# A change to a kernel

A Trainium2 kernel in raw Bass. Each change is traced through the code before it is run; then its result is given, and at the end why.

## The inputs

The reference program's inputs, by name, type and shape:

~~~text
x: float32 [8, 512, 256]
ctx_1024: float32 [8, 1601, 256]
L0_xattn_Wq: float32 [256, 256]
L0_xattn_bq: float32 [256]
L0_xattn_Wk: float32 [256, 256]
L0_xattn_bk: float32 [256]
L0_xattn_Wv: float32 [256, 256]
L0_xattn_bv: float32 [256]
L0_xattn_Wo: float32 [256, 256]
L0_xattn_bo: float32 [256]
L0_ffn_w_gate: float32 [704, 256]
L0_ffn_w_up: float32 [704, 256]
L0_ffn_w_down: float32 [256, 704]
~~~

## The kernel

This version passes the check below. Parts that the changes do not touch are left out, as marked.

~~~python
import concourse.bass as bass
from concourse import mybir
from contextlib import ExitStack
F32 = mybir.dt.float32
BF16 = mybir.dt.bfloat16
I32 = mybir.dt.int32
ALU = mybir.AluOpType
ACT = mybir.ActivationFunctionType
AX = mybir.AxisListType
B, S, E, T, H, D = 8, 512, 256, 1601, 16, 16
I = 704
NC2 = E // 128
QT = S // 128
NKT = 13
KROWS = [124, 124] + [123] * 11
KOFF = [sum(KROWS[:i]) for i in range(NKT)]
CW = [401, 400, 400, 400]
COFF = [0, 401, 801, 1201]
TP = 1602
HG = 4
NG = H // HG
STEPS = NG * NKT
NB = 16
NF = (I + 127) // 128
FW = [128] * (I // 128) + ([I % 128] if I % 128 else [])
IH = I // 2
WP = 88
WT = I // WP
K_PARTS = [0, 0, 0, 1, 1, 2]
Q_PARTS = [0, 1, 2, 0, 1, 0]
NBLK = len(K_PARTS)
MAXROW = NBLK * D
SCALE = float(D) ** -0.5
TINY = 1e-12
ROUND = 1.5 * 2.0 ** 22
EXPONENT = 0x7F800000
LN_EPS = 1e-5
G_LAST = (NG - 1) * NKT
PVT_LAST = ("pvT", NG - 1, 0)
EARLY = {38: [("ctxT", 0, 0), ("ctxT", 1, 0)], 39: [("xnT", 0, 0), ("xnT", 1, 0)], 40: [("q", 0, 0), ("ctxT", 2, 0)],
         41: [("q", 1, 0), ("ctxT", 3, 0), ("k", 0, 0)], 42: [("ctxT", 4, 0), ("ctxT", 5, 0), ("k", 1, 0)],
         43: [("ctxT", 6, 0), ("k", 2, 0)], 44: [("k", 3, 0)]}
MAX_EARLY = {50: 4, 51: 5}
PE_ORDER = [("pv", 0), ("r", 2), ("v", 0), ("r", 3), PVT_LAST, ("r", 3), ("v", 1), ("attT", 0), ("attT", 1), ("r", 3),
            ("o", 0), ("r", 3), ("o", 1), ("r", 3)] + [("v", j) for j in range(2, 7)] + [("k", c) for c in range(4)] \
    + [("xqT", 0), ("xqT", 1), ("r", 3)] + [("gu", t) for t in range(QT)]
R_PRE = sum(x[1] for x in PE_ORDER if x[0] == "r")
DVE_ORDER = [("r", 5), PVT_LAST, ("r", 6), ("o", 0), ("r", 3), ("o", 1), ("norm", 0)]
DVE_BETWEEN = []
G_SPLITS = NC2 + len(CW)
def ring_jobs(mine):
    jobs = []
    for name, key in (x[:2] for x in PE_ORDER):
        for n, width in ((("gate", 2),) if name == "gu" else ((name, 1),)):
            if n not in ("r", "pv", "pvT") and mine(n, key):
                jobs.append((n, key, width, "F" if n in ("attT", "o", "xqT", "gate") else "P"))
    return jobs
def vector_takes(name, key):
    return name == "o"
A_JOBS = ring_jobs(lambda name, key: not vector_takes(name, key))
D_JOBS = ring_jobs(vector_takes)
class Ring:
    def __init__(self, jobs):
        self.index = {(n, k): i for i, (n, k, _, _) in enumerate(jobs)}
        self.kind = [f for _, _, _, f in jobs]
        self.banks, at = [], 0
        for _, _, w, _ in jobs:
            self.banks.append((0, 1) if w == 2 else (at,))
            at = 0 if w == 2 else 1 - at
        self.n, self.n_p = len(jobs), self.kind.count("P")
    def runs(self, it, i):
        return it.kind == "loop" or self.kind[i] == ("P" if it.kind == "first" else "F")
    def value(self, it, count):
        ran = sum(self.runs(it, i) for i in range(count))
        return ran if it.kind == "first" else it.b(self.n, self.n_p - self.n + ran)
    def done(self, it, name, key):
        return self.value(it, self.index[(name, key)] + 1)
    def free(self, it, name, key):
        i = self.index[(name, key)]
        prior = [j for j in range(i) if set(self.banks[j]) & set(self.banks[i]) and self.runs(it, j)]
        return self.value(it, prior[-1] + 1) if prior else 0
    def all_done(self, it):
        return self.value(it, self.n)
A = Ring(A_JOBS)
DR = Ring(D_JOBS)
class Iteration:
    def __init__(self, kind, i, ahead):
        self.kind, self.i, self.ahead = kind, i, ahead
    def b(self, per, k):
        if isinstance(self.i, int):
            return (self.i + self.ahead) * per + k
        assert self.ahead * per + k > 0
        return self.i * per + (self.ahead * per + k)
    def f(self, per, k):
        return self.b(per, k - per)
R_MAX = HG * QT * len(CW)
R_PER_STEP = 5
NM_LAG = 3
R_MORE = {}
R_EARLY = 16
HQT_AT = (6, 11, 20, 27)
FFN_FRONT = {0: [("max", 0)], 1: [("scales", 0)], 2: [("max", 1)], 3: [("scales", 1)], 4: [("power", 0)], 5: [("magic", 0)],
             16: [("power", 2)], 17: [("magic", 2)], 23: [("power", 3)], 24: [("magic", 3)]}
FFN_BACK = {8: [("power", 1), ("magic", 1)], 12: [("max", 2), ("scales", 2)], 21: [("max", 3), ("scales", 3)]}
HQT = [[("hqT", t, half) for half in range(2)] for t in range(QT)]
def r_plan():
    stream = [("max", g, j) for g in range(NG) for j in range(R_MAX)]
    for g in range(NG):
        stream.insert(min((g + 1) * R_MAX + NM_LAG + g, len(stream)), ("nm", g, 0))
    n0 = R_MAX + 1 + R_EARLY
    before, stream = stream[:n0], stream[n0:]
    steps = []
    for n in range(G_LAST):
        g, kt = divmod(n, NKT)
        k = R_PER_STEP + R_MORE.get(n, 0)
        jobs, stream = stream[:k], stream[k:]
        for _, later, _ in jobs:
            assert n < later * NKT - 1
        if g > 0 and kt == 1:
            jobs.append(("pvT", g - 1, 0))
        steps.append(jobs)
    assert not stream
    return before, steps
R_BEFORE, R_STEPS = r_plan()
for step, count in MAX_EARLY.items():
    EARLY[step], R_BEFORE = EARLY.get(step, []) + R_BEFORE[:count], R_BEFORE[count:]
def ffn_jobs(n):
    jobs = []
    for t, at in enumerate(HQT_AT):
        if n == at:
            jobs += HQT[t]
        if n == at + 1:
            jobs.append(("down", t, 0))
    return jobs
PVT_2 = ("pvT", NG - 2, 0)
EARLY_ALL = [x for n in sorted(EARLY) for x in EARLY[n]]
R_SEQ = {"first": EARLY_ALL + R_BEFORE + [x for s in R_STEPS for x in s],
         "loop": [x for n in range(G_LAST - 1, STEPS) for x in [PVT_2] * (n == G_LAST + 1) + EARLY.get(n, [])]
         + R_BEFORE[:5] + [PVT_LAST] + R_BEFORE[5:] + [x for n, s in enumerate(R_STEPS) for x in s + ffn_jobs(n)],
         "last": [PVT_2, PVT_LAST] + [x for t in range(QT) for x in HQT[t] + [("down", t, 0)]]}
IN_FRONT = {"first": len(EARLY_ALL), "loop": len(EARLY_ALL) + 1, "last": 1}
class RRing:
    def __init__(self):
        self.index = {k: {x: i for i, x in enumerate(seq)} for k, seq in R_SEQ.items()}
        self.shift = {"first": 0, "loop": len(R_SEQ["first"]) % 3, "last": len(R_SEQ["first"]) % 3}
        assert len(R_SEQ["loop"]) % 3 == 0
        for k in ("first", "loop"):
            assert all(x[0] != "hqT" for x in R_SEQ[k][-2:])
    def bank(self, it, job):
        return (self.index[it.kind][job] + self.shift[it.kind]) % 3
    def value(self, it, ran, jobs=lambda x: True):
        n = {k: sum(map(jobs, seq)) for k, seq in R_SEQ.items()}
        return ran if it.kind == "first" else it.b(n["loop"], n["first"] - n["loop"] + ran)
    def full(self, it, job):
        return self.value(it, self.index[it.kind][job] + 1)
    def taken(self, it, job):
        def mine(x):
            return (x[0] == "hqT") == (job[0] == "hqT")
        return self.value(it, sum(map(mine, R_SEQ[it.kind][:self.index[it.kind][job] + 1])), mine)
    def before(self, it, job):
        n = self.index[it.kind][job]
        return R_SEQ[it.kind][n - 3] if n >= 3 else n - 2
RR = RRing()
GU_R = [[2, 1, 2, 1, 2, 1, 2, 2]] * 3 + [[2] * 8]
LINKS_V, LINKS_VF = 35, 41
def xattn_ffn(nc, x, ctx_in, wqT, wkT, wvT, woT, bq, bk, bv, bo, w_gate, w_up, w_down, out, scr_k, scr_q):
    es = ExitStack()
    with es:
        def sb(name, shape, dt=F32):
            return es.enter_context(nc.sbuf_tensor(name, shape, dt))
        def ps(name, shape):
            return es.enter_context(nc.psum_tensor(name, shape, F32))
        def sem(name):
            return es.enter_context(nc.semaphore(name))
        ident = sb("ident", [128, 128])
        wq, wk, wv, wo = (sb(n, [128, NC2, E]) for n in ("wq", "wk", "wv", "wo"))
        one = sb("one", [128, 1])
        bqk, bvc = sb("bqk", [128, 2, NC2]), sb("bvc", [128, NC2])
        bvl, bob = sb("bvl", [128, NC2, 128]), sb("bob", [128, E])
        wguT = sb("wguT", [128, NC2, 2 * I])
        wdT = sb("wdT", [128, NF, E])
        cin = sb("cin", [128, NKT * E])
# ... lines 183 to 187 left out
        qp = sb("qp", [128, NC2, 3, S], BF16)
        kstack = sb("kstack", [MAXROW + 3, H, TP], BF16)
        qstack = sb("qstack", [MAXROW + 3, H, S], BF16)
        vv = sb("vv", [128, NKT, H, D + 1])
        REG = 8 * 402 + 2 * S
        reg = sb("reg", [128, REG])
        prob = reg[:, 0:2 * HG * S].rearrange("p (s h n) -> p s h n", s=2, h=HG)
        hb = sb("hb", [128, 3 * I])
        attTr = reg[:, 3216:3216 + NC2 * S].rearrange("p (c n) -> p c n", c=NC2)
        hqT = cin[:, 0:NF * 128].rearrange("p (f n) -> p f n", f=NF)
        mt = [cin[:, NF * 128 + I * j:NF * 128 + I * (j + 1)] for j in range(2)]
        kx = [(hb if j < 4 else reg)[:, 402 * j:402 * j + 401] for j in range(8)]
        ht = [hb[:, I * j:I * (j + 1)] for j in range(3)] + [cin[:, NF * 128 + 2 * I:NF * 128 + 3 * I]]
        xin = sb("xin", [128, QT, E])
        xb = sb("xb", [128, QT, E])
        x1 = sb("x1", [128, QT, E])
        qx = [x1[:, 2 * j:2 * j + 2, :].rearrange("p t n -> p (t n)") for j in range(2)]
        xq = sb("xq", [128, QT * E])
        xq3 = xq[:, :].rearrange("p (t n) -> p t n", t=QT)
        mx2 = cin[:, 0:QT * E]
        att = sb("att", [128, QT, E])
        rowsT = sb("rowsT", [128, NC2, S])
        pvs = sb("pvs", [128, S])
        st6, mv = sb("st6", [128, QT, 6]), sb("mv", [128, QT, 2])
        ve, hv, rs, tmp4 = (sb(n, [128, QT]) for n in ("ve", "hv", "rs", "tmp4"))
        ax, sx, rx = (sb(n, [128, QT * E // NB]) for n in ("ax", "sx", "rx"))
        ah, sh, rh = (sb(n, [128, QT, I // NB]) for n in ("ah", "sh", "rh"))
        aw, sw, rw = (hb[:, 384 * j:384 * (j + 1)].rearrange("p (u n) -> p u n", u=3) for j in range(3))
        cmx = sb("cmx", [128, 2, HG * QT, len(CW)])
        nmx = sb("nmx", [128, 2, HG * QT])
        nmf, nmr = sb("nmf", [HG * QT, 128]), sb("nmr", [HG * QT, 128])
        nmp = sb("nmp", [HG * QT, 2, 3, 128], BF16)
        rec = sb("rec", [128, QT, HG])
        up = [ctxT[:, I * j:I * (j + 1)] for j in range(2)]
        wraw = [ctxT[0:WP, 0:WT * E], kparts[0:WP, 0:2 * WT * E].bitcast(F32),
                qp[:, :, :, :].rearrange("p m a n -> p (m a n)")[:, 0:2 * NC2 * I].bitcast(F32)]
        wtmp = cin[:, 0:WT * E]
        st = ps("st", [128, 4, S])
        rb = ps("rb", [128, 3, S])
        pvb = ps("pvb", [128, S])
        s_const, s_ones, s_w, s_wraw, s_ctx, s_x = (sem(n) for n in ("s_const", "s_ones", "s_w", "s_wraw", "s_ctx", "s_x"))
        a_full, a_free, d_full, d_free = (sem(n) for n in ("a_full", "a_free", "d_full", "d_free"))
        r_full, r_free, ra_free = sem("r_full"), sem("r_free"), sem("ra_free")
        st_full, exp_done, pv_done, pvs_done = (sem(n) for n in ("st_full", "exp_done", "pv_done", "pvs_done"))
        v_link, vf_link, w_link, g_link = (sem(n) for n in ("v_link", "vf_link", "w_link", "g_link"))
        xn_ready, xb_ready, xq_ready = (sem(n) for n in ("xn_ready", "xb_ready", "xq_ready"))
        split_v, split_g = sem("split_v"), sem("split_g")
        k_scr = [sem("k_scr0"), sem("k_scr1"), sem("k_scr2")]
        q_scr, q_stack = sem("q_scr"), [sem("q_stack0"), sem("q_stack1"), sem("q_stack_rest")]
        k_stack = [sem(f"k_stack{g}") for g in range(NG)]
        nm_row = [sem(f"nm_row{g}") for g in range(NG)]
        nmx_ready, nmp_ready = sem("nmx_ready"), sem("nmp_ready")
# ... lines 240 to 245 left out
        def need(eng, s, value):
            if not isinstance(value, int) or value > 0:
                eng.wait_ge(s, value)
        def iterations(eng, body):
            body(Iteration("first", 0, 0))
            with eng.Fori(0, B - 1) as i:
                body(Iteration("loop", i, 1))
            body(Iteration("last", 0, B))
        def ctx_piece(j, src):
            w = sum(KROWS[2 * j:2 * j + 2])
            return cT[:, :, KOFF[2 * j]:KOFF[2 * j] + w], src.rearrange("p (c n) -> p c n", c=NC2)[:, :, 0:w]
        WJOBS = [("gu", u, c, half) for u in range(2) for c in range(NC2) for half in range(2)] \
            + [("d", p, 0, 0) for p in range(3)]
        NW = len(WJOBS)
        block = es.enter_context(nc.Block())
        @block.sync
        def _(sp):
            def loads(it):
                bi = it.i + it.ahead
                n0 = 2 * KROWS[0]
                sp.dma_start(xin[:, :, :], x[bi, :, :].rearrange("(t p) n -> p t n", p=128)).then_inc(s_x, 16)
                sp.dma_start(ctx_rows[0:KROWS[0], 0:2, :], ctx_in[bi, 0:n0, :].rearrange("(t p) n -> p t n", t=2)).then_inc(s_ctx, 16)
                sp.dma_start(ctx_rows[0:KROWS[2], 2:NKT, :], ctx_in[bi, n0:T, :].rearrange("(t p) n -> p t n", t=NKT - 2)).then_inc(s_ctx, 16)
            def body(it):
                def maxima_in(g, per=it.b):
                    sp.wait_ge(nmp_ready, per(NG, g + 1))
                    for a in range(3):
                        dst = qstack[MAXROW + a:MAXROW + a + 1, HG * g:HG * (g + 1), :]
                        sp.dma_start(dst, nmp[:, g % 2, a, :]).then_inc(nm_row[g], 16)
                if it.kind != "last":
# ... lines 276 to 285 left out
                    def parts_out(m, p0, p1, n0, n1, s):
                        sp.dma_start(scr_k[m * 128 + p0:m * 128 + p1, :, n0:n1], kp[p0:p1, :, n0:n1]).then_inc(s, 16)
                    def q_out(m):
                        sp.wait_ge(split_g, it.b(G_SPLITS, m + 1))
                        sp.dma_start(scr_q[m * 128:(m + 1) * 128, :, :], qp[:, m, :, :]).then_inc(q_scr, 16)
                        sp.wait_ge(q_scr, it.b(32, 16 * (m + 1)))
                    def stack_in(g):
                        src = scr_k.rearrange("(h i) a n -> i h a n", i=D)
                        for blk, a in enumerate(K_PARTS):
                            sp.dma_start(kstack[blk * D:(blk + 1) * D, HG * g:HG * (g + 1), 0:T],
                                         src[:, HG * g:HG * (g + 1), a, :]).then_inc(k_stack[g], 16)
                    def q_in(h0, h1, s):
                        for blk, a in enumerate(Q_PARTS):
                            sp.dma_start(qstack[blk * D:(blk + 1) * D, h0:h1, :],
                                         scr_q.rearrange("(h i) a n -> i h a n", i=D)[:, h0:h1, a, :]).then_inc(s, 16)
# ... lines 301 to 320 left out
                def weights_in():
                    sp.wait_ge(a_full, A.done(it, "v", 6))
                    for u, src in enumerate((w_gate, w_up)):
                        sp.dma_start(wraw[u].rearrange("p (t n) -> p t n", t=WT), src.rearrange("(t p) n -> p t n", p=WP)).then_inc(s_wraw, 16)
                    sp.dma_start(wraw[2].rearrange("p (t n) -> p t n", t=NC2), w_down.rearrange("(t p) n -> p t n", p=128)).then_inc(s_wraw, 16)
                def rows_out(t):
                    sp.wait_ge(r_free, RR.taken(it, ("down", t, 0)))
                    sp.dma_start(out[it.i + (it.ahead - 1), t * 128:(t + 1) * 128, :], x1[:, t, :]).then_inc(s_out, 16)
                if it.kind == "last":
# ... lines 330 to 340 left out
        def _(pe):
            mm = nc.tensor.matmul
            def body(it):
                def a_begin(name, key):
                    need(pe, a_free, A.free(it, name, key))
                    return [st[:, n, :] for n in A.banks[A.index[(name, key)]]]
                def d_begin(name, key):
                    need(pe, d_free, DR.free(it, name, key))
                    return [st[:, 2 + n, :] for n in DR.banks[DR.index[(name, key)]]]
                def rows_T(bank, c, rows):
                    for t in range(QT):
                        last = nc.tensor.transpose(bank[:, t * 128:(t + 1) * 128], rows[:, t, c * 128:(c + 1) * 128], ident[:, :])
                    return last
                def transposed(name, c, rows):
                    bank, = a_begin(name, c)
                    rows_T(bank, c, rows).then_inc(a_full, 1)
                def attT(c):
                    if c == 0:
                        pe.wait_ge(r_free, RR.taken(it, PVT_LAST))
                    transposed("attT", c, att)
                def xqT(c):
                    if c == 0:
                        pe.wait_ge(xq_ready, it.f(1, 1))
                    transposed("xqT", c, xq3)
                def o(p):
                    if p == 0:
                        pe.wait_ge(a_free, A.done(it, "attT", 1))
                    bank, = d_begin("o", p)
                    for t in range(2):
                        rows = slice((2 * p + t) * 128, (2 * p + t + 1) * 128)
                        for c in range(NC2):
                            last = mm(bank[:, t * E:(t + 1) * E], attTr[:, c, rows], wo[:, c, :], start=(t == 0 and c == 0), stop=(c == NC2 - 1), skip_group_check=True)
                    last.then_inc(d_full, 1)
                def early(kind, j, o):
                    if kind == "xnT":
                        if j == 0:
                            pe.wait_ge(xn_ready, it.b(1, 1))
                        return rows_T(o, j, xq3)
                    if kind == "ctxT":
                        if j == 0:
                            pe.wait_ge(s_ctx, it.b(32, 32))
                        for kt in range(2 * j, min(2 * j + 2, NKT)):
                            for c in range(NC2):
                                w = KROWS[kt]
                                off = c * E + KOFF[kt] - KOFF[2 * j]
                                last = nc.tensor.transpose(o[:, off:off + w], ctx_rows[0:w, kt, c * 128:(c + 1) * 128], ident[0:w, 0:w])
                        return last
                    if kind == "q":
                        if j == 0:
                            if it.kind == "first":
                                pe.wait_ge(s_w, 11 * 16)
                            pe.wait_ge(r_free, RR.taken(it, ("xnT", 1, 0)))
                        for c in range(NC2):
                            last = mm(o, wq[:, c, j * 128:(j + 1) * 128], rowsT[:, c, :], start=(c == 0), stop=(c == NC2 - 1))
                        return last
                    w = CW[j]
                    piece = min(n for n in range(7) if (KOFF + [T] * 2)[2 * n + 2] >= COFF[j] + w)
                    pe.wait_ge(r_free, RR.taken(it, ("ctxT", piece, 0)))
                    return k_piece(0, j, o)
                def k_piece(m, n, bank):
                    w = CW[n]
                    for c in range(NC2):
                        last = mm(bank[:, 0:w], wk[:, c, m * 128:(m + 1) * 128], cT[:, c, COFF[n]:COFF[n] + w], start=(c == 0), stop=(c == NC2 - 1))
                    return last
                def k(n):
                    bank, = a_begin("k", n)
                    k_piece(1, n, bank).then_inc(a_full, 1)
                def v_rows(j):
                    if j == 0:
                        pe.wait_ge(r_free, RR.taken(it, ("ctxT", 6, 0)))
                    bank, = a_begin("v", j)
                    for kt in range(2 * j, min(2 * j + 2, NKT)):
                        w = KROWS[kt]
                        for c in range(NC2):
                            last = mm(bank[0:w, (kt % 2) * E:(kt % 2 + 1) * E], cT[:, c, KOFF[kt]:KOFF[kt] + w], wv[:, c, :],
                                      start=(kt % 2 == 0 and c == 0), stop=(c == NC2 - 1), skip_group_check=True)
                    last.then_inc(a_full, 1)
                def gate_up(t, fill):
# ... lines 419 to 421 left out
                    for name, full, first in (("gate", a_full, 0), ("up", up_full, I)):
# ... lines 423 to 430 left out
                        for half in range(2):
                            for c in range(NC2):
                                last = mm(banks[half][:, 0:IH], rowsT[:, c, t * 128:(t + 1) * 128],
                                          wguT[:, c, first + half * IH:first + (half + 1) * IH], start=(c == 0), stop=(c == NC2 - 1))
                                if half == 1 and c == 1:
                                    last.then_inc(full, 1)
                                fill(GU_R[t][n])
                                n += 1
                def r_job(job):
                    kind, g, j = job
                    prior = RR.before(it, job)
                    if isinstance(prior, tuple):
                        pe.wait_ge(ra_free if prior[0] == "hqT" else r_free, RR.taken(it, prior))
                    elif it.kind != "first":
                        pe.wait_ge(r_free, RR.value(it, prior, lambda x: x[0] != "hqT"))
                    o = rb[:, RR.bank(it, job), :]
                    if kind in ("xnT", "ctxT", "q", "k"):
                        last = early(kind, g, o)
                    elif kind == "max":
                        u, n2 = divmod(j, len(CW))
                        hd, t = HG * g + u // QT, u % QT
                        if j == 0:
                            pe.wait_ge(k_stack[g], it.b(NBLK * 16, NBLK * 16))
                            if g < 3:
                                pe.wait_ge(q_stack[g], it.b(NBLK * 16, NBLK * 16))
                        last = mm(o[:, 0:CW[n2]], qstack[0:MAXROW, hd, t * 128:(t + 1) * 128],
                                  kstack[0:MAXROW, hd, COFF[n2]:COFF[n2] + CW[n2]], start=True, stop=True)
                    elif kind == "nm":
                        pe.wait_ge(nmx_ready, it.b(NG, g + 1))
                        last = nc.tensor.transpose(o[0:HG * QT, 0:128], nmx[:, g % 2, :], ident[:, :])
                    elif kind == "hqT":
                        if j == 0 and it.kind == "last":
                            pe.wait_ge(hq_v if g % 2 else hq_ready, g // 2 + 1 if g % 2 else it.f(QT, g // 2 + 1))
                        elif j == 0:
                            pe.wait_ge(hq_ready, it.f(QT, g + 1))
                        for n, f in enumerate(range(4 * j, min(4 * j + 4, NF))):
                            last = nc.tensor.transpose(o[0:FW[f], n * 128:(n + 1) * 128], ht[g][:, f * 128:f * 128 + FW[f]], ident[:, :])
                    elif kind == "down":
                        pe.wait_ge(ra_free, RR.taken(it, ("hqT", g, 1)))
                        for f in range(NF):
                            last = mm(o[:, 0:E], hqT[0:FW[f], f, :], wdT[0:FW[f], f, :], start=(f == 0), stop=(f == NF - 1))
                    else:
                        pe.wait_ge(pvs_done, it.f(NG, g + 1) if g >= NG - 2 else it.b(NG, g + 1))
                        for t in range(QT):
                            last = nc.tensor.transpose(o[:, t * 128:(t + 1) * 128], pvs[:, t * 128:(t + 1) * 128], ident[:, :])
                    last.then_inc(r_full, 1)
                def scores(n, pair, per):
                    g, kt = divmod(n, NKT)
                    job = 2 * n + pair
                    if n == 0:
                        need(pe, a_free, A.all_done(it))
                        need(pe, d_free, DR.all_done(it))
                        if it.kind == "loop":
                            pe.wait_ge(up_free, it.f(QT, QT))
                    else:
# ... lines 486 to 488 left out
                    for h in range(2):
                        hd = HG * g + 2 * pair + h
                        last = mm(st[0:KROWS[kt], 2 * pair + h, :], kstack[:, hd, KOFF[kt]:KOFF[kt] + KROWS[kt]], qstack[:, hd, :], start=True, stop=True)
                    last.then_inc(st_full, 1)
                def weighted(n, per):
                    g, kt = divmod(n, NKT)
                    w = KROWS[kt]
                    if kt == 0:
                        need(pe, pvs_done, per(NG, g))
                    if n == 0:
                        pe.wait_ge(a_free, A.done(it, "v", 6))
                    pe.wait_ge(exp_done, per(2 * STEPS, 2 * n + 2))
                    for h in range(HG):
                        last = mm(pvb[32 * h:32 * h + D + 1, :], vv[0:w, kt, HG * g + h, :], prob[0:w, n % 2, h, :], start=(kt == 0), stop=(kt == NKT - 1))
                    last.then_inc(pv_done, 1)
                def step(n, per, jobs):
                    scores(n, 0, per)
                    for job in jobs[0:2]:
                        r_job(job)
                    scores(n, 1, per)
                    for job in jobs[2:4]:
                        r_job(job)
                    if n:
                        weighted(n - 1, per)
                    for job in jobs[4:]:
                        r_job(job)
                if it.kind == "first":
# ... lines 516 to 519 left out
                    for c in range(NC2):
                        last = mm(st[:, 0, 0:E], bvl[:, c, :], wo[:, c, :], start=(c == 0), stop=(c == NC2 - 1))
                    last.then_inc(bo_full, 1)
                    pe.wait_ge(bo_ready, 1)
                else:
                    for job in EARLY[G_LAST - 1] if it.kind == "loop" else []:
                        r_job(job)
                    for n in range(G_LAST, STEPS):
                        jobs = [PVT_2] if n == G_LAST + 1 else []
                        step(n, it.f, jobs + (EARLY.get(n, []) if it.kind == "loop" else []))
                    pe.wait_ge(exp_done, it.b(2 * STEPS, -1))
                todo = list(R_BEFORE if it.kind != "last" else [])
                def fill(n):
                    for _ in range(min(n, len(todo))):
                        r_job(todo.pop(0))
# ... lines 535 to 586 left out
        def _(act):
            def body(it):
                def a_take(name, key):
                    act.wait_ge(a_full, A.done(it, name, key))
                    return [st[:, n, :] for n in A.banks[A.index[(name, key)]]]
                def take_output(g):
                    if g == NG - 2:
                        act.wait_ge(r_full, RR.value(it, 0))
                    elif g:
                        act.wait_ge(r_full, RR.full(it, ("pvT", g - 1, 0)))
                    elif it.kind != "first":
                        act.wait_ge(r_full, RR.full(it, PVT_LAST))
                    act.wait_ge(pv_done, (it.f if g >= NG - 2 else it.b)(STEPS, NKT * (g + 1)))
                    nc.scalar.copy(pvs[:, :], pvb[:, :]).then_inc(pvs_done, 1)
                def k_take(n):
                    if n == 0:
                        act.wait_ge(k_scr[0], it.b(64, 64))
                        act.wait_ge(k_scr[1], it.b(16, 16))
                    src, = a_take("k", n)
                    w = CW[n]
                    nc.scalar.activation(kx[4 + n][:, 0:w], src[:, 0:w], ACT.Identity, bias=bqk[:, 1, 1:2])
                    nc.scalar.activation(kp[:, 0, COFF[n]:COFF[n] + w], src[:, 0:w], ACT.Identity, bias=bqk[:, 1, 1:2]).then_inc(a_free, 1)
                def v_take(j):
                    src, = a_take("v", j)
                    for kt in range(2 * j, min(2 * j + 2, NKT)):
                        w = KROWS[kt]
                        last = nc.scalar.copy(vv[0:w, kt, :, 0:D], src[0:w, (kt % 2) * E:(kt % 2 + 1) * E].rearrange("p (h d) -> p h d", h=H))
                    last.then_inc(a_free, 1)
                def rows_take(name):
                    def take(c):
                        src, = a_take(name, c)
                        nc.scalar.copy((attTr if name == "attT" else rowsT)[:, c, :], src).then_inc(a_free, 1)
                    return take
                def silu(t):
                    a_take("gate", t)
                    nc.scalar.activation(ht[t].rearrange("p (h n) -> p h n", h=2), st[:, 0:2, 0:IH], ACT.Silu).then_inc(a_free, 1)
                    act.wait_ge(up_full, it.f(QT, t + 1))
                    if t >= 2:
                        act.wait_ge(h_done, it.f(QT, t - 1))
                    nc.scalar.copy(up[t % 2].rearrange("p (h n) -> p h n", h=2), st[:, 2:4, 0:IH]).then_inc(up_free, 1)
                def hqT_take(t):
                    if t:
                        act.wait_ge(r_full, RR.full(it, ("down", t - 1, 0)))
                    for job in HQT[t]:
                        src = rb[:, RR.bank(it, job), :]
                        act.wait_ge(r_full, RR.full(it, job))
                        if job[2] == 0:
                            nc.scalar.copy(hqT[:, 0:4, :], src.rearrange("p (f n) -> p f n", f=4)).then_inc(ra_free, 1)
                        else:
                            nc.scalar.copy(hqT[:, 4, :], src[:, 0:128])
                            nc.scalar.copy(hqT[0:FW[5], 5, :], src[0:FW[5], 128:256]).then_inc(ra_free, 1)
                def exps(n, per):
                    for pair in range(2):
                        act.wait_ge(st_full, per(2 * STEPS, 2 * n + pair + 1))
                        if pair == 0:
                            need(act, pv_done, per(STEPS, n - 1))
                        kt = n % NKT
                        nc.scalar.activation(prob[0:KROWS[kt], n % 2, 2 * pair:2 * pair + 2, :], st[0:KROWS[kt], 2 * pair:2 * pair + 2, :],
                                             ACT.Exp, scale=SCALE).then_inc(exp_done, 1)
# ... lines 646 to 683 left out
        def _(dve):
# ... lines 685 to 687 left out
            def body(it):
                count = {"v": 0, "f": 0, "w": 0}
                def link(ins, which="v"):
                    count[which] += 1
                    s, value = {"v": (v_link, lambda n: it.b(LINKS_V, n)), "f": (vf_link, lambda n: it.f(LINKS_VF, n)),
                                "w": (w_link, lambda n: n)}[which]
                    ins.then_inc(s, 1)
                    dve.wait_ge(s, value(count[which]))
# ... lines 696 to 713 left out
                def block_max(vals, amax, which):
                    link(v.tensor_reduce(amax, vals.rearrange("p (a c) -> p a c", c=NB), op=ALU.max, axis=AX.X, apply_absolute_value=True), which)
                def scales(amax, sc, rc, which):
                    link(v.tensor_scalar(sc, amax, 1.0 / 6.0, TINY, ALU.mult, ALU.max), which)
                    link(v.reciprocal(rc, sc), which)
                    return v.tensor_scalar(rc, rc, 1.0 - 2.0 ** -24, None, ALU.mult)
                def blocks(ap):
                    return ap.rearrange("p (a c) -> p a c", c=NB)
                def over(sc, n):
                    return sc.unsqueeze(2).to_broadcast([sc.shape[0], n, NB])
                def power(vals, m, which):
                    link(v.tensor_scalar(m.bitcast(I32), vals.bitcast(I32), EXPONENT, None, ALU.bitwise_and), which)
                def magic(m):
                    return v.tensor_scalar(m, m, 1.0, ROUND, ALU.max, ALU.mult)
                def quantize(vals, m, amax, sc, rc, which, between=lambda: None):
                    n = vals.shape[-1] // NB
                    block_max(vals, amax, which)
                    link(scales(amax, sc, rc, which), which)
                    between()
                    link(v.tensor_tensor(blocks(vals), blocks(vals), over(rc, n), ALU.mult), which)
                    between()
                    power(vals, m, which)
                    link(magic(m), which)
                    between()
                    link(v.tensor_tensor(vals, vals, m, ALU.add), which)
# ... lines 739 to 742 left out
                def d_take(name, key):
                    dve.wait_ge(d_full, DR.done(it, name, key))
                    return [st[:, 2 + n, :] for n in DR.banks[DR.index[(name, key)]]]
                def split(full, parts, w):
                    link(v.tensor_tensor(full, full, parts[:, 0, 0:w], ALU.subtract))
                    link(v.tensor_copy(parts[:, 1, 0:w], full))
                    v.tensor_tensor(parts[:, 2, 0:w], full, parts[:, 1, 0:w], ALU.subtract).then_inc(split_v, 1)
                def r_job(job):
# ... lines 751 to 753 left out
                    if kind == "xnT":
                        v.tensor_copy(rowsT[:, g, :], src).then_inc(r_free, 1)
                    elif kind == "ctxT":
                        v.tensor_copy(*ctx_piece(g, src)).then_inc(r_free, 1)
                    elif kind == "q":
                        if g == 0:
                            if it.kind == "first":
                                dve.wait_ge(s_w, 11 * 16)
                            need(dve, q_scr, it.b(32, 0))
                        v.tensor_scalar(qx[g], src, bqk[:, 0, g:g + 1], None, ALU.add)
                        v.tensor_scalar(qp[:, g, 0, :], src, bqk[:, 0, g:g + 1], None, ALU.add).then_inc(r_free, 1)
                    elif kind == "k":
                        if g == 0:
                            need(dve, k_scr[2], it.b(16, 0))
                        w = CW[g]
                        full, parts = kx[g][:, 0:w], kp[:, :, COFF[g]:COFF[g] + w]
                        v.tensor_scalar(full, src[:, 0:w], bqk[:, 1, 0:1], None, ALU.add)
                        v.tensor_scalar(parts[:, 0, :], src[:, 0:w], bqk[:, 1, 0:1], None, ALU.add).then_inc(r_free, 1)
                        dve.wait_ge(r_free, RR.taken(it, job))
                        split(full, parts, w)
                    elif kind == "max":
                        u, n2 = divmod(j, len(CW))
                        v.tensor_reduce(cmx[:, g % 2, u, n2:n2 + 1], src[:, 0:CW[n2]], op=ALU.max, axis=AX.X).then_inc(r_free, 1)
                        if j == R_MAX - 1:
                            dve.wait_ge(r_free, RR.taken(it, job))
                            v.tensor_reduce(nmx[:, g % 2, :], cmx[:, g % 2, :, :], op=ALU.max, axis=AX.X, negate=True).then_inc(nmx_ready, 1)
                    elif kind == "nm":
                        if g >= 2:
                            dve.wait_ge(nm_row[g - 2], it.b(48, 48))
                        else:
                            need(dve, nm_row[g + 2], it.b(48, 0))
                        parts = nmp[:, g % 2, :, :]
                        v.tensor_copy(nmf[:, :], src[0:HG * QT, 0:128]).then_inc(r_free, 1)
                        dve.wait_ge(r_free, RR.taken(it, job))
                        link(v.tensor_copy(parts[:, 0, :], nmf[:, :]))
                        link(v.tensor_tensor(nmr[:, :], nmf[:, :], parts[:, 0, :], ALU.subtract))
                        link(v.tensor_copy(parts[:, 1, :], nmr[:, :]))
                        v.tensor_tensor(parts[:, 2, :], nmr[:, :], parts[:, 1, :], ALU.subtract).then_inc(nmp_ready, 1)
                    elif kind == "down":
                        v.tensor_tensor(x1[:, g, :], x1[:, g, :], src[:, 0:E], ALU.add).then_inc(r_free, 1)
                    else:
                        o4 = src.rearrange("p (t h d) -> p t h d", t=QT, h=HG)
                        if job == PVT_2:
                            dve.wait_ge(r_free, RR.value(it, 0, lambda x: x[0] != "hqT"))
                        elif g or it.kind != "first":
                            dve.wait_ge(r_free, RR.taken(it, ("pvT", g - 1, 0) if g else PVT_LAST))
                        link(v.reciprocal(rec[:, :, :], o4[:, :, :, D]), "f" if g >= NG - 2 else "v")
                        v.tensor_tensor(att[:, :, HG * D * g:HG * D * (g + 1)].rearrange("p t (h d) -> p t h d", h=HG), o4[:, :, :, 0:D],
                                        rec[:, :, :].unsqueeze(3).to_broadcast([128, QT, HG, D]), ALU.mult).then_inc(r_free, 1)
                if it.kind != "last":
                    dve.wait_ge(s_x, it.b(16, 16))
                    row_norm(xin, xq3, "v").then_inc(xn_ready, 1)
                for job in R_SEQ[it.kind][:IN_FRONT[it.kind]]:
                    r_job(job)
                todo = list(R_BEFORE if it.kind != "last" else [])
                def take_r(n=1):
                    for _ in range(min(n, len(todo))):
                        r_job(todo.pop(0))
                def residual(p):
                    if p == 0:
                        dve.wait_ge(xb_ready, it.f(1, 1))
                        if it.kind == "loop":
                            dve.wait_ge(split_g, it.b(G_SPLITS, NC2))
                    src, = d_take("o", p)
                    v.tensor_tensor(x1[:, 2 * p:2 * p + 2, :], src.rearrange("p (t n) -> p t n", t=2), xb[:, 2 * p:2 * p + 2, :], ALU.add).then_inc(d_free, 1)
# ... lines 819 to 821 left out
                def step(item):
                    name, key = item[:2] if item else (None, None)
                    if name == "r":
                        take_r(key)
                    elif name == "pvT" and it.kind != "first":
                        r_job(item)
                    elif name == "o" and it.kind != "first":
                        residual(key)
                    elif name == "norm" and it.kind != "first":
                        dve.wait_ge(d_free, DR.done(it, "o", 1))
                        link(row_norm(x1, xq3, "f"), "f")
                for item in DVE_ORDER:
                    step(item)
                between = list(DVE_BETWEEN)
# ... lines 836 to 839 left out
                def h_tile(t):
                    dve.wait_ge(up_free, it.f(QT, t + 1))
                    v.tensor_tensor(ht[t], ht[t], up[t % 2], ALU.mult).then_inc(h_done, 1)
                def ffn_steps(steps):
                    for what, t in steps:
                        if what == "max":
                            dve.wait_ge(h_done, it.f(QT, t + 1))
                            block_max(ht[t], ah[:, t, :], "f")
                        elif what == "scales":
                            scales(ah[:, t, :], sh[:, t, :], rh[:, t, :], "f").then_inc(h_ready, 1)
                        elif what == "power":
                            made = t if it.kind == "loop" else t // 2
                            dve.wait_ge(y_ready, it.f(QT, made + 1))
                            if t >= 2:
                                dve.wait_ge(hq_ready, it.f(QT, t - 1 if it.kind == "loop" else made))
                            power(ht[t], mt[t % 2], "f")
                        else:
                            magic(mt[t % 2]).then_inc(m_ready, 1)
                take_r(len(todo))
                if it.kind != "last":
                    def weight_scales(u):
                        w, p = wraw[u], (WP, WP, 128)[u]
                        k = w.shape[-1] // NB
                        dve.wait_ge(s_wraw, 48)
                        block_max(w, aw[0:p, u, 0:k], "w")
                        scales(aw[0:p, u, 0:k], sw[0:p, u, 0:k], rw[0:p, u, 0:k], "w").then_inc(ws_ready, 1)
                    def weight_powers(u):
                        w, p = wraw[u], (WP, WP, 128)[u]
                        dve.wait_ge(wy_ready, u + 1)
                        if u:
                            dve.wait_ge(wq_done, u)
                        power(w, wtmp[0:p, 0:w.shape[-1]], "w")
                        magic(wtmp[0:p, 0:w.shape[-1]]).then_inc(wm_ready, 1)
                    weight_steps = {5: (weight_scales, 0), 6: (weight_scales, 1), 7: (weight_scales, 2),
                                    10: (weight_powers, 0), 18: (weight_powers, 1), 26: (weight_powers, 2)}
                    for n in range(G_LAST):
                        if it.kind == "first" and n in weight_steps:
                            step, u = weight_steps[n]
                            step(u)
                        if it.kind == "loop":
                            ffn_steps(FFN_FRONT.get(n, []))
                        for job in R_STEPS[n]:
                            r_job(job)
                        if it.kind == "loop":
                            ffn_steps(FFN_BACK.get(n, []))
                            for job in ffn_jobs(n):
                                if job[0] == "down":
                                    r_job(job)
                    if it.kind == "loop":
                        dve.wait_ge(s_out, it.f(QT * 16, QT * 16))
                    assert count["v"] == LINKS_V, count
                else:
                    def whole(t):
                        quantize(ht[t], mt[t % 2], ah[:, t, :], sh[:, t, :], rh[:, t, :], "f").then_inc(hq_v, 1)
                    for t in (0, 1):
                        h_tile(2 * t)
                        ffn_steps([("max", 2 * t), ("scales", 2 * t)])
                        h_tile(2 * t + 1)
                        if t == 0:
                            ffn_steps([("power", 0), ("magic", 0)])
                            dve.wait_ge(h_done, it.f(QT, 2))
                            whole(1)
                    ffn_steps([("power", 2), ("magic", 2)])
                    dve.wait_ge(h_done, it.f(QT, QT))
                    whole(3)
                    for t in range(QT):
                        r_job(("down", t, 0))
                if it.kind == "loop":
                    assert count["f"] == LINKS_VF, count
            iterations(dve, body)
        @block.gpsimd
        def _(pool):
# ... lines 912 to 917 left out
            pool.wait_ge(s_const, 1)
            g_.memset(kstack[MAXROW:MAXROW + 3, :, :].bitcast(F32), 1.0 + 2.0 ** -23 * 0x3F80).then_inc(g_link, 1)
            pool.wait_ge(s_w, 11 * 16)
            pool.wait_ge(g_link, 3)
# ... lines 922 to 924 left out
            def body(it):
                if it.kind != "last":
                    def x_bias():
                        pool.wait_ge(s_x, it.b(16, 16))
                        if it.kind != "first":
                            pool.wait_ge(d_free, DR.done(it, "o", 1))
                        else:
                            pool.wait_ge(bo_ready, 1)
                        g_.tensor_tensor(xb[:, :, :], xin[:, :, :], bob[:, :].unsqueeze(1).to_broadcast([128, QT, E]), ALU.add).then_inc(xb_ready, 1)
                    work = [(m, qx[m], qp[:, m, :, :]) for m in range(NC2)] \
                        + [(n, kx[4 + n][:, 0:w], kp[:, :, COFF[n]:COFF[n] + w]) for n, w in enumerate(CW)]
                    for n, (key, full, parts) in enumerate(work):
                        if n == NC2:
                            x_bias()
                        if n < NC2:
                            pool.wait_ge(r_free, RR.taken(it, ("q", key, 0)))
                        else:
                            pool.wait_ge(a_free, A.done(it, "k", key))
# ... lines 943 to 948 left out
                    def wblocks(ap):
                        return ap.rearrange("p (a c) -> p a c", c=NB)
# ... lines 951 to 963 left out
                    def blocks(ap):
                        return ap.rearrange("p (a c) -> p a c", c=NB)
                    def over(sc):
                        return sc.unsqueeze(2).to_broadcast([128, I // NB, NB])
                    def scaled(t, n):
                        pool.wait_ge(h_ready, it.f(QT, n + 1))
                        g_.tensor_tensor(blocks(ht[t]), blocks(ht[t]), over(rh[:, t, :]), ALU.mult).then_inc(y_ready, 1)
                    def rounded(t, n):
                        y, m = ht[t], mt[t % 2]
                        pool.wait_ge(m_ready, it.f(QT, n + 1))
                        g_.tensor_tensor(y, y, m, ALU.add).then_inc(q_step, 1)
                        pool.wait_ge(q_step, it.f(2 * QT, 2 * n + 1))
                        g_.tensor_tensor(y, y, m, ALU.subtract).then_inc(q_step, 1)
                        pool.wait_ge(q_step, it.f(2 * QT, 2 * n + 2))
                        g_.tensor_tensor(blocks(y), blocks(y), over(sh[:, t, :]), ALU.mult).then_inc(hq_ready, 1)
# ... lines 979 to 985 left out
_INS = [("x", "x"), ("ctx_in", "ctx_1024"), ("wqT", "L0_xattn_Wq"), ("wkT", "L0_xattn_Wk"), ("wvT", "L0_xattn_Wv"), ("woT", "L0_xattn_Wo"),
        ("bq", "L0_xattn_bq"), ("bk", "L0_xattn_bk"), ("bv", "L0_xattn_bv"), ("bo", "L0_xattn_bo"),
        ("w_gate", "L0_ffn_w_gate"), ("w_up", "L0_ffn_w_up"), ("w_down", "L0_ffn_w_down")]
def kernel(**inputs):
# ... lines 990 to 995 left out
    for name, key in _INS:
# ... lines 997 to 999 left out
        args.append(nc.dram_tensor(name, a.shape, _mybir.dt.from_np(a.dtype), kind="ExternalInput").ap())
    out = nc.dram_tensor("out", (B, S, E), _mybir.dt.float32, kind="ExternalOutput").ap()
    scr_k = nc.dram_tensor("scr_k", (E, 3, T), _mybir.dt.bfloat16, kind="Internal").ap()
    scr_q = nc.dram_tensor("scr_q", (E, 3, S), _mybir.dt.bfloat16, kind="Internal").ap()
# ... lines 1004 to 1007 left out
~~~

## The check

Each version is built for the chip and then run in the instruction-level simulator with its race detector on. The run must end, and the outputs must be finite and agree with the reference within bounds. A version can fail by a data race, a semaphore race, a deadlock, NaN or inf, wrong values, a read of memory that it has not written, or a refusal by the build. The simulator fills memory that was never written with NaN and refuses most reads of bytes that still belong to an earlier tile.

## Change 1, to the kernel above

~~~diff
--- before.py
+++ after.py
@@ -40,12 +40,13 @@
 EARLY = {38: [("ctxT", 0, 0), ("ctxT", 1, 0)], 39: [("xnT", 0, 0), ("xnT", 1, 0)], 40: [("q", 0, 0), ("ctxT", 2, 0)],
          41: [("q", 1, 0), ("ctxT", 3, 0), ("k", 0, 0)], 42: [("ctxT", 4, 0), ("ctxT", 5, 0), ("k", 1, 0)],
          43: [("ctxT", 6, 0), ("k", 2, 0)], 44: [("k", 3, 0)]}
-MAX_EARLY = {50: 4, 51: 5}
-PE_ORDER = [("pv", 0), ("r", 2), ("v", 0), ("r", 3), PVT_LAST, ("r", 3), ("v", 1), ("attT", 0), ("attT", 1), ("r", 3),
-            ("o", 0), ("r", 3), ("o", 1), ("r", 3)] + [("v", j) for j in range(2, 7)] + [("k", c) for c in range(4)] \
+MAX_EARLY = {50: 3, 51: 4}
+PE_ORDER = [("pv", 0), ("r", 2), ("v", 0), ("r", 2), PVT_LAST, ("r", 2), ("v", 1), ("attT", 0), ("attT", 1), ("r", 3),
+            ("o", 0), ("r", 2), ("o", 1), ("r", 3)] + [("v", j) for j in range(2, 7)] + [("k", c) for c in range(4)] \
     + [("xqT", 0), ("xqT", 1), ("r", 3)] + [("gu", t) for t in range(QT)]
 R_PRE = sum(x[1] for x in PE_ORDER if x[0] == "r")
-DVE_ORDER = [("r", 5), PVT_LAST, ("r", 6), ("o", 0), ("r", 3), ("o", 1), ("norm", 0)]
+DVE_ORDER = [x for x in PE_ORDER[:PE_ORDER.index(("o", 1)) + 1] if x[0] in ("r", "pvT", "o")] + [("norm", 0)]
+R_FRONT = sum(x[1] for x in PE_ORDER[:PE_ORDER.index(PVT_LAST)] if x[0] == "r")
 DVE_BETWEEN = []
 G_SPLITS = NC2 + len(CW)
 def ring_jobs(mine):
@@ -93,13 +94,18 @@
         return self.i * per + (self.ahead * per + k)
     def f(self, per, k):
         return self.b(per, k - per)
-R_MAX = HG * QT * len(CW)
-R_PER_STEP = 5
-NM_LAG = 3
+BANK = 512
+FULL = T // BANK
+REST = T - FULL * BANK
+R_HEAD = QT * FULL + 1
+R_MAX = HG * R_HEAD
+R_PER_STEP = 4
+NM_LAG = 2
 R_MORE = {}
-R_EARLY = 16
-HQT_AT = (6, 11, 20, 27)
-FFN_FRONT = {0: [("max", 0)], 1: [("scales", 0)], 2: [("max", 1)], 3: [("scales", 1)], 4: [("power", 0)], 5: [("magic", 0)],
+R_EARLY = 14
+HQT_AT = (7, 11, 20, 27)
+FFN_AMONG = {27: [("max", 0)], 26: [("scales", 0)]}
+FFN_FRONT = {1: [("max", 1)], 2: [("scales", 1)], 4: [("power", 0)], 5: [("magic", 0)],
              16: [("power", 2)], 17: [("magic", 2)], 23: [("power", 3)], 24: [("magic", 3)]}
 FFN_BACK = {8: [("power", 1), ("magic", 1)], 12: [("max", 2), ("scales", 2)], 21: [("max", 3), ("scales", 3)]}
 HQT = [[("hqT", t, half) for half in range(2)] for t in range(QT)]
@@ -136,7 +142,7 @@
 EARLY_ALL = [x for n in sorted(EARLY) for x in EARLY[n]]
 R_SEQ = {"first": EARLY_ALL + R_BEFORE + [x for s in R_STEPS for x in s],
          "loop": [x for n in range(G_LAST - 1, STEPS) for x in [PVT_2] * (n == G_LAST + 1) + EARLY.get(n, [])]
-         + R_BEFORE[:5] + [PVT_LAST] + R_BEFORE[5:] + [x for n, s in enumerate(R_STEPS) for x in s + ffn_jobs(n)],
+         + R_BEFORE[:R_FRONT] + [PVT_LAST] + R_BEFORE[R_FRONT:] + [x for n, s in enumerate(R_STEPS) for x in s + ffn_jobs(n)],
          "last": [PVT_2, PVT_LAST] + [x for t in range(QT) for x in HQT[t] + [("down", t, 0)]]}
 IN_FRONT = {"first": len(EARLY_ALL), "loop": len(EARLY_ALL) + 1, "last": 1}
 class RRing:
@@ -161,7 +167,7 @@
         n = self.index[it.kind][job]
         return R_SEQ[it.kind][n - 3] if n >= 3 else n - 2
 RR = RRing()
-GU_R = [[2, 1, 2, 1, 2, 1, 2, 2]] * 3 + [[2] * 8]
+GU_R = [[1, 2, 1, 2, 1, 1, 2, 1]] * 3 + [[2] * 8]
 LINKS_V, LINKS_VF = 35, 41
 def xattn_ffn(nc, x, ctx_in, wqT, wkT, wvT, woT, bq, bk, bv, bo, w_gate, w_up, w_down, out, scr_k, scr_q):
     es = ExitStack()
@@ -213,7 +219,7 @@
         ax, sx, rx = (sb(n, [128, QT * E // NB]) for n in ("ax", "sx", "rx"))
         ah, sh, rh = (sb(n, [128, QT, I // NB]) for n in ("ah", "sh", "rh"))
         aw, sw, rw = (hb[:, 384 * j:384 * (j + 1)].rearrange("p (u n) -> p u n", u=3) for j in range(3))
-        cmx = sb("cmx", [128, 2, HG * QT, len(CW)])
+        cmx = sb("cmx", [128, 2, HG * QT, FULL + 1])
         nmx = sb("nmx", [128, 2, HG * QT])
         nmf, nmr = sb("nmf", [HG * QT, 128]), sb("nmr", [HG * QT, 128])
         nmp = sb("nmp", [HG * QT, 2, 3, 128], BF16)
@@ -447,14 +453,15 @@
                     if kind in ("xnT", "ctxT", "q", "k"):
                         last = early(kind, g, o)
                     elif kind == "max":
-                        u, n2 = divmod(j, len(CW))
-                        hd, t = HG * g + u // QT, u % QT
+                        h, piece = divmod(j, R_HEAD)
+                        hd = HG * g + h
                         if j == 0:
-                            pe.wait_ge(k_stack[g], it.b(NBLK * 16, NBLK * 16))
+                            pe.wait_ge(k_stack[g], it.b(48, 48))
                             if g < 3:
-                                pe.wait_ge(q_stack[g], it.b(NBLK * 16, NBLK * 16))
-                        last = mm(o[:, 0:CW[n2]], qstack[0:MAXROW, hd, t * 128:(t + 1) * 128],
-                                  kstack[0:MAXROW, hd, COFF[n2]:COFF[n2] + CW[n2]], start=True, stop=True)
+                                pe.wait_ge(q_stack[g], it.b(48, 48))
+                        t, n = divmod(piece, FULL)
+                        for t, k0, w, at in [(t, n * BANK, BANK, 0)] if piece < R_HEAD - 1 else [(t, FULL * BANK, REST, t * REST) for t in range(QT)]:
+                            last = mm(o[:, at:at + w], qstack[0:MAXROW, hd, t * 128:(t + 1) * 128], kstack[0:MAXROW, hd, k0:k0 + w], start=True, stop=True)
                     elif kind == "nm":
                         pe.wait_ge(nmx_ready, it.b(NG, g + 1))
                         last = nc.tensor.transpose(o[0:HG * QT, 0:128], nmx[:, g % 2, :], ident[:, :])
@@ -772,8 +779,13 @@
                         dve.wait_ge(r_free, RR.taken(it, job))
                         split(full, parts, w)
                     elif kind == "max":
-                        u, n2 = divmod(j, len(CW))
-                        v.tensor_reduce(cmx[:, g % 2, u, n2:n2 + 1], src[:, 0:CW[n2]], op=ALU.max, axis=AX.X).then_inc(r_free, 1)
+                        h, piece = divmod(j, R_HEAD)
+                        t, n = divmod(piece, FULL)
+                        if piece < R_HEAD - 1:
+                            v.tensor_reduce(cmx[:, g % 2, h * QT + t, n:n + 1], src, op=ALU.max, axis=AX.X).then_inc(r_free, 1)
+                        else:
+                            v.tensor_reduce(cmx[:, g % 2, h * QT:(h + 1) * QT, FULL], src[:, 0:QT * REST].rearrange("p (t n) -> p t n", t=QT),
+                                            op=ALU.max, axis=AX.X).then_inc(r_free, 1)
                         if j == R_MAX - 1:
                             dve.wait_ge(r_free, RR.taken(it, job))
                             v.tensor_reduce(nmx[:, g % 2, :], cmx[:, g % 2, :, :], op=ALU.max, axis=AX.X, negate=True).then_inc(nmx_ready, 1)
@@ -855,7 +867,10 @@
                             power(ht[t], mt[t % 2], "f")
                         else:
                             magic(mt[t % 2]).then_inc(m_ready, 1)
-                take_r(len(todo))
+                while todo:
+                    if it.kind == "loop":
+                        ffn_steps(FFN_AMONG.get(len(todo), []))
+                    take_r()
                 if it.kind != "last":
                     def weight_scales(u):
                         w, p = wraw[u], (WP, WP, 128)[u]
~~~

### Trace

1. Hunks in order.
- `MAX_EARLY`, `PE_ORDER`, `DVE_ORDER`, `R_FRONT`: how many rb-ring jobs run early, on PE and DVE.
- `BANK`, `FULL`, `REST`, `R_HEAD`, `R_MAX`, `R_PER_STEP`, `NM_LAG`, `R_EARLY`, `HQT_AT`, `FFN_AMONG`, `FFN_FRONT`: count and placing of max, nm, hqT and FFN steps.
- `R_SEQ["loop"]`: PVT_LAST placed at `R_FRONT`.
- `GU_R`: fills among the gate/up matmuls.
- `cmx`: last dimension `FULL + 1`.
- PE `max`: new shapes into an rb bank; waits on `k_stack[g]` and `q_stack[g]` become 48.
- DVE `max`: new reduce shapes into `cmx`.
- DVE drain of `todo`: FFN steps placed inside it.

2. Sizes. FULL = 1601 // 512 = 3, REST = 65, R_HEAD = 13, R_MAX = 52. `cmx` is still [128, 2, 16, 4], so no space changes. The stream holds 208 max + 4 nm = 212 jobs. The nm positions are 54, 107, 160 and 211. `before` takes 52 + 1 + 14 = 67, leaving 145. At 4 per step over 39 steps there are 156 places, so `assert not stream` holds. nm 1 falls at (107 - 67) // 4 = step 10 < 12, nm 2 at step 23 < 25, nm 3 at step 36 < 38. `assert n < later * NKT - 1` holds.

3. Ring length. EARLY holds 15 + 7 = 22 jobs, and R_BEFORE then 60. Loop: 23 + 60 + 1 + (145 + 2) + 12 = 243, divisible by 3. First: 22 + 60 + 147 = 229, shift 1. The last two jobs are not hqT. Both ring assertions are met.

4. Does PE order still equal DVE order? PE issues r 2, r 2, PVT_LAST, r 2, r 3, o 0, r 2, o 1. DVE takes the same list by construction, and `R_FRONT` = 4 puts PVT_LAST behind four jobs in `R_SEQ`. PE's 17 jobs before gate/up plus 33 fills in the first three tiles make 50; the last tile offers 16 places for the remaining 10. The 60 jobs all find a place.

5. Is the new max shape legal? Piece 0 is (t 0, k0 0, w 512), exactly one 2 KiB fp32 bank. Piece 7 gives divmod(7, 3) = (2, 1): k0 512. Piece 11 gives (3, 2): k0 1024. Piece 12 issues four matmuls of 65 columns at 0, 65, 130 and 195, ending at 260 in the same bank, and reads kstack columns 1536:1601 of 1602. Each has `start=True, stop=True`. The Trainium skill's PSUM page says the flag clears bits and not data, so the earlier 65-column results stay; none of them accumulates further.

6. DVE side. Piece 12 reduces [128, 4, 65] to `cmx[:, g % 2, h * QT:(h + 1) * QT, FULL]`, shape [128, 4]. Pieces 0 to 11 write columns 0 to 2 for each t. All 64 entries of a group are written by j = 51, whose following reduce has `dve.wait_ge(r_free, RR.taken(it, job))`. Row `h * QT + t` equals the old `u`. That closes the maxima's indexing.

7. Does nm with lag 2 deadlock? After max 51, PE issues jobs 52 and 53 and then waits on `nmx_ready`. DVE makes nmx directly after taking job 51 and waits only on its own increment. There is no cycle.

8. FFN_AMONG. DVE enters the drain with 60 - 11 = 49 jobs if the omitted lines 836 to 839 take none, and at 27 left it waits for `h_done` 1. It has then freed 33 jobs. PE finishes issuing gate/up 0 by job 28, so it is not held by ring banks at that point. The producer of h in the loop kind stands in omitted lines. The same three links move without changing their number, so `LINKS_VF` = 41 keeps its count. The printed lines show no cycle. HQT_AT 7 follows magic 0 at step 5, so that production is still ahead of its consumer.

9. Now the altered wait: `pe.wait_ge(k_stack[g], it.b(48, 48))`. Who increments? `stack_in(g)` runs `for blk, a in enumerate(K_PARTS)` with K_PARTS = [0, 0, 0, 1, 1, 2], six DMAs, each `.then_inc(k_stack[g], 16)`: 96 per iteration. `q_in` likewise issues six, 96 per call. The diff touches neither function nor `K_PARTS`, `Q_PARTS` or `NBLK`. Is 48 enough for what the matmul reads? It reads `kstack[0:MAXROW, ...]` with MAXROW = 6 * 16 = 96 rows, so all six blocks are read. At 48, even in-order completion gives rows 0:48 only; rows 48:96 may still be under write.

10. Does another wait before the first max cover it? PE's `r_job` orders on `r_free`/`ra_free` of the job three earlier, which DVE or ScalarE raises after taking a PSUM bank; DVE's q and k jobs do not wait for the stack DMAs. Max jobs 0 to 6 sit in EARLY steps 50 and 51, and for "first" they are part of EARLY_ALL, in front of R_BEFORE. The omitted lines include part of the "first" branch, but the wait shown in `r_job` is the only printed wait on `k_stack`. The `nmp_ready` chain comes after the maxima.

11. Later trips. Loop trip i = 0 has ahead 1: `it.b(48, 48)` = 96, while k_stack[g] already reached 96 in "first". The wait passes before any of the new batch's DMAs lands. At i = 3 the threshold is 240 against 384 left over from four earlier batches. So the wait no longer orders the new writes of `kstack` or `qstack` before the PE reads at all; the gap grows with each batch.

12. Could it instead count as a semaphore race? Six DMAs raise one semaphore without a wait between them. The DMA page of the Trainium skill says each DMA counts up in sixteen parts, DMAs are not ordered with one another, and an intermediate value does not tell which bytes landed. A threshold of 48 can be met by mixed parts, so C is a real rival. The memory conflict holds even if the queue is modelled in order: DMAs 4 to 6 write rows 48:96 with nothing between them and the matmul.

13. Ranking. Ring counts, shapes and orders close. The shortened waits leave reads of kstack and qstack by PE unordered against SP's DMAs, from the first max job of the first batch. In the first batch unlanded rows could also surface as a read of memory that it has not written, but the race detector should meet the unordered pair there. The forecast is a data race, with a semaphore race as second.

Verdict before the run: it fails with a data race (chance of passing: 3 in 100).

### Result

The version failed with a semaphore race.

~~~text
SemaphoreRace: PE (I-399) waits for semaphore $133 k_stack0 >= 48, which can be met by SP (I-84) (incremented it to 16), SP (I-85) (incremented it to 32), SP (I-86) (incremented it to 48) and also by SP (I-86) (incremented it to 48), SP (I-87) (incremented it to 64), SP (I-88) (incremented it to 80): on hardware the wait may pass after either.
~~~

## Trying a fix

Steps 9 and 12 found this. PE's wait for `k_stack0` >= 48 can be met by three of the six 16-increments, SP (I-84) to (I-88) in the message. A repair must wait for all six, `NBLK * 16` = 96; `q_stack[g]` carries the same slip.

~~~diff
--- before.py
+++ after.py
@@ -457,7 +457,7 @@
                         hd = HG * g + h
                         if j == 0:
-                            pe.wait_ge(k_stack[g], it.b(48, 48))
+                            pe.wait_ge(k_stack[g], it.b(NBLK * 16, NBLK * 16))
                             if g < 3:
-                                pe.wait_ge(q_stack[g], it.b(48, 48))
+                                pe.wait_ge(q_stack[g], it.b(NBLK * 16, NBLK * 16))
                         t, n = divmod(piece, FULL)
                         for t, k0, w, at in [(t, n * BANK, BANK, 0)] if piece < R_HEAD - 1 else [(t, FULL * BANK, REST, t * REST) for t in range(QT)]:
~~~

Both waits again ask for the full 96 per batch, so no subset of the six DMAs can meet them and every stacked row has landed before the first maximum. The new risk is a later wait, but `stack_in` and `q_in` do not depend on the maxima of the same group in the printed lines. A fault hidden by the first could still show in the moved FFN steps or the new ring order, where some lines are left out. A pass is likely. Chance of passing: 90 in 100.

The patched version passed the check.

The run confirms that waiting for `NBLK * 16` per batch removes the semaphore race, and that no other fault stood behind it in the simulator; the patched version was not run on a chip. The patch cures the fault and keeps the new maxima, fills and FFN placing. It gives up only the shortened waits. The `q_stack[g]` line was mended with it, but no run tested that line alone.

## Why change 1 failed

A wait on DMA completions for a count that is not already met is sound only when every increment that it does not count is ordered after the wait or after the increments that it counts. At 48 three of the six DMAs are left uncounted, and they are ordered after neither. The DMA page of the Trainium skill gives the reason: an intermediate value does not tell which bytes landed. Before the change the threshold was the whole batch of six.

A chip would be harmed: unlanded rows can be read, and in loop trip 0 the threshold is already reached in the first batch (not run).

The trace in hindsight. Step 9 found the right line and the right count, six DMAs and 96 against 48. Step 12 then raised the semaphore race and set it aside because "The memory conflict holds even if the queue is modelled in order". That shows that a conflict exists, not which check meets it first. Step 13 assumed that "the race detector should meet the unordered pair there" without comparing the two events.

The order could be seen as likely from print. The threshold lies strictly inside six unordered increments, so the wait itself is ambiguous, and PE meets `pe.wait_ge(k_stack[g], ...)` before it issues the max matmul that reads `kstack`. In the first batch the semaphore fault came ahead of the read.

The recounted numbers of other steps hold: 60 jobs in `R_BEFORE`, ring lengths 229 and 243, `R_FRONT` 4, and in step 11 240 against 384. The patched version leaves the job count, the ring lengths and `R_FRONT` as they were and raises the 240 to 480, and it passed.

To carry over. When a change alters the threshold of a wait on DMA completions, count every DMA that raises that semaphore per batch. If that count is not already met and the threshold leaves out a DMA that is ordered neither after the wait nor after the DMAs that the wait counts, forecast a semaphore race at the wait ahead of a data race at the read behind it.
